# A change to a kernel

A Trainium2 kernel in raw Bass. Each change is traced through the code before it is run; then its result is given, and at the end why.

## The inputs

From the reference program:

~~~python
kernel_name = 'mk_seq_postln_d1_jaxref_r4_40f791'
~~~

The reference program's inputs, by name, type and shape:

~~~text
L0_attn_hidden_states: float32 [16, 512, 256]
L0_attn_Wq: float32 [256, 256]
L0_attn_bq: float32 [256]
L0_attn_Wk: float32 [256, 256]
L0_attn_bk: float32 [256]
L0_attn_Wv: float32 [256, 256]
L0_attn_bv: float32 [256]
L0_attn_Wo: float32 [256, 256]
L0_attn_bo: float32 [256]
L0_ffn_w_gate: float32 [704, 256]
L0_ffn_w_up: float32 [704, 256]
L0_ffn_w_down: float32 [256, 704]
~~~

## The kernel

This version passes the check below. Parts that the changes do not touch are left out, as marked.

~~~python
from contextlib import ExitStack
import concourse.bass as bass
from concourse import mybir
F32 = mybir.dt.float32
F32R = mybir.dt.float32r
BF16 = mybir.dt.bfloat16
U16 = mybir.dt.uint16
U32 = mybir.dt.uint32
I32 = mybir.dt.int32
ALU = mybir.AluOpType
ACT = mybir.ActivationFunctionType
AX_X = mybir.AxisListType.X
P = 128
T = 4
HD = 16
BLK = 16
FEPS = 1e-6
LN_EPS = 1e-5
TINY = 1e-12
SHY = 1.0 + 2.0 ** -22
NEWTON = 3
LN_OPS = 4 + 3 * NEWTON
def need(eng, sem, count):
    if not (isinstance(count, int) and count <= 0):
        eng.wait_ge(sem, count)
def layer_kernel(nc, x_tok, x_feat, Wq, bq, Wk, bk, Wv, bv, Wo, bo, w_ffn, I, out):
    D, TOK = x_feat.shape
    NT = TOK // P
    NS = NT // T
    KC = D // P
    HB = P // HD
    NH = D // HD
    NW = w_ffn.shape[0]
    IC = NW // 3
    IP = IC * P
    DC = IC // KC
    HALF = I // 2
    NB = I // BLK
    XB = D // BLK
    with ExitStack() as ctx:
        def sb(name, shape, dt=F32):
            return ctx.enter_context(nc.sbuf_tensor(name, shape, dt))
        def sem(name):
            return ctx.enter_context(nc.semaphore(name))
# ... lines 45 to 53 left out
        ident = sb("ident", [P, P])
        mask = sb("mask", [P, KC, P])
        qkv_hi = sb("qkv_hi", [P, KC, 3 * D], F32R)
        qkv_lo = sb("qkv_lo", [P, KC, 3 * D], F32R)
        bias_f = sb("bias_f", [P, 3 * D])
        bias_r = sb("bias_r", [P, 3 * D], F32R)
        ones_r = sb("ones_r", [P, P], F32R)
        wo = sb("wo", [P, KC, D])
        bo_b = sb("bo_b", [P, D])
        wf_hi = sb("wf_hi", [P, KC, NW * P], F32R)
        wf_lo = sb("wf_lo", [P, KC, NW * P], F32R)
        SCRATCH = 14400
        scratch = sb("scratch", [P, SCRATCH])
        taken = [0]
        rounded = sb("rounded", [P, 20 * KC * P], F32R)
        taken_r = [0]
        def cube_r(a, b):
            at = taken_r[0]
            taken_r[0] = at + a * b
            return rounded[:, at:at + a * b].rearrange("p (a b) -> p a b", a=a)
        def part(words, dt=F32):
            at = taken[0]
            taken[0] = at + words
            assert taken[0] <= SCRATCH
            view = scratch[:, at:at + words]
            return view if dt == F32 else view.bitcast(dt)
        def cube(a, b):
            return part(a * b).rearrange("p (a b) -> p a b", a=a)
        w_qkv = part(KC * 3 * D).rearrange("p (c n) -> p c n", c=KC)
        w_raw = part(D)
        w_xn = part(D)
        w_bf = part(D // 2, BF16)
        w_mg = part(D // 2, BF16)
        w_c = part(D // 2, BF16)
        w_g = part(D // 2, BF16)
        w_q = part(D)
        w_mx, w_sc, w_s2, w_inv = (part(XB) for _ in range(4))
        xt_raw = [cube(KC, P) for _ in range(T)]
        xt_hi = [cube_r(KC, P) for _ in range(T)]
        xt_lo = [cube_r(KC, P) for _ in range(T)]
        x_in = [part(D) for _ in range(T)]
        x_bo = [part(D) for _ in range(T)]
        qt_hi = [cube_r(KC, P) for _ in range(T)]
        qt_lo = [cube_r(KC, P) for _ in range(T)]
        c_hi = cube_r(KC, D)
        c_lo = cube_r(KC, D)
        prob = [part(2 * D) for _ in range(2)]
        feat = [part(2 * D) for _ in range(2)]
        v_sb = [part(D) for _ in range(2)]
        hmax = [part(2 * NH) for _ in range(2)]
        hsum = [part(2 * NH) for _ in range(2)]
        hrec = [part(2 * NH) for _ in range(2)]
        kv_m = cube(KC, P)
        taken[0] = taken_r[0] = 0
        xqt_hi = [cube_r(KC, P) for _ in range(2)]
        xqt_lo = [cube_r(KC, P) for _ in range(2)]
        hqt_hi = [cube_r(IC, P) for _ in range(2)]
        hqt_lo = [cube_r(IC, P) for _ in range(2)]
        gated = [part(HALF) for _ in range(2)]
        hid = [part(I) for _ in range(2)]
        hxn = [part(I) for _ in range(2)]
        hbf = [part(I // 2, BF16) for _ in range(2)]
        hmg = [part(I // 2, BF16) for _ in range(2)]
        hc = [part(I // 2, BF16) for _ in range(2)]
        hg = [part(I // 2, BF16) for _ in range(2)]
        hq = [part(IP) for _ in range(2)]
        bmx, bsc, bs2, binv = ([part(NB) for _ in range(2)] for _ in range(4))
        e_xn = [part(2 * D) for _ in range(2)]
        e_bf, e_mg, e_c, e_g = ([part(D, BF16) for _ in range(2)] for _ in range(4))
        e_mx, e_sc, e_s2, e_inv = ([part(2 * XB) for _ in range(2)] for _ in range(4))
        xq = part(T * D)
        o_t = [part(D) for _ in range(T)]
        bank = [ctx.enter_context(nc.psum_tensor(f"bank{k}", [P, 512], F32)) for k in range(6)]
        wide = ctx.enter_context(nc.psum_tensor("wide", [P, 1024], F32))
        pqk, pv = bank[0:2], bank[2:4]
        pqt, pkv = bank[4], bank[5]
        pc, po = wide[:, 0:512], wide[:, 512:1024]
        pg, pu = [bank[0], bank[2]], [bank[1], bank[3]]
        pxt, pd = bank[4], bank[5]
        ld_qkv, ld_bias, ld_wo, st_out = sem("ld_qkv"), sem("ld_bias"), sem("ld_wo"), [sem(f"st_out{k}") for k in range(T)]
        ld_w = sem("ld_w")
        ld_xt = [sem(f"ld_xt{k}") for k in range(T)]
        ld_x = [sem(f"ld_x{k}") for k in range(T)]
        consts, pads = sem("consts"), sem("pads")
        wq_hi_s, wq_lo_s, bias_s = sem("wq_hi_s"), sem("wq_lo_s"), sem("bias_s")
        w_max, w_s2s, w_invs, w_scs, w_xns, w_bfs, w_ands, w_mgs, w_cs, w_gs, w_qs, w_t, w_his, w_los = (
            sem(f"w_{k}") for k in "max s2 inv sc xn bf and mg c g q t hi lo".split())
        a_xhi, a_xlo, a_xbo, a_qk, a_qkv, a_max, a_sub, a_exp, a_v, a_sum, a_eps, a_rec, a_feat = (
            sem(f"a_{k}") for k in "xhi xlo xbo qk qkv max sub exp v sum eps rec feat".split())
        a_post, a_qhi, a_qlo, a_kvm, a_c, a_chi, a_clo, a_out, a_res, a_sm, a_nm, a_sq, a_ln, a_x1 = (
            sem(f"a_{k}") for k in "post qhi qlo kvm c chi clo out res sm nm sq ln x1".split())
# ... lines 145 to 152 left out
        block = ctx.enter_context(nc.Block())
        A_FROM, A_LOOP, A_TO = -1, (4, NS - 1), NS + 4
        B_FROM, B_LOOP, B_TO = -2, (4, NS - 2), NS + 3
        def live(i, t, ahead=0):
            return not isinstance(i, int) or 0 <= T * i + t + ahead < NT
        def live_seq(i, ahead=0, count=NS):
            return not isinstance(i, int) or 0 <= i + ahead < count
        def pair(i, t, ahead):
            return 2 * i + (t + ahead) // 2, (t + ahead) // 2 % 2
        def run(eng, first, loop, end, steps):
            for i in range(first, loop[0]):
                steps(i)
            with eng.Fori(loop[0], loop[1]) as i:
                steps(i)
            for i in range(loop[1], end):
                steps(i)
        def rows(m):
            return bass.ds(m * D, D)
        def heads(ap):
            return ap.rearrange("p (h d) -> p h d", d=HD)
        def blocks(ap):
            return ap.rearrange("p (b e) -> p b e", e=BLK)
        def over(ap, n, e=BLK):
            return ap.unsqueeze(2).broadcast_to((P, n, e))
        @block.sync
        def _(sp):
            for k, w in enumerate((Wq, Wk, Wv)):
                sp.dma_start(w_qkv[:, :, k * D:(k + 1) * D],
                             w.rearrange("(c p) n -> p c n", p=P)).then_inc(ld_qkv, 16)
            for k, b in enumerate((bq, bk, bv)):
                for row in (0, 32):
                    sp.dma_start(bias_f[row:row + 1, k * D:(k + 1) * D],
                                 b.rearrange("(a n) -> a n", a=1)).then_inc(ld_bias, 16)
            sp.dma_start(wo[:, :, :], Wo.rearrange("(c p) n -> p c n", p=P)).then_inc(ld_wo, 16)
            sp.dma_start(bo_b[:, :], bo.rearrange("(a n) -> a n", a=1).broadcast_to((P, D))).then_inc(ld_wo, 16)
            def loads(i):
                for t in range(T):
                    m = T * i + t
                    if live(i, t):
                        need(sp, a_xhi, m - T + 1)
                        need(sp, a_xlo, m - T + 1)
                        sp.dma_start(xt_raw[t],
                                     x_feat.rearrange("(c p) n -> p c n", p=P)[:, :, bass.ds(m * P, P)]
                                     ).then_inc(ld_xt[t], 16)
                    if live(i, t, -6):
                        s = (t - 6) % T
                        need(sp, a_xbo, m - 6 - T + 1)
                        sp.dma_start(x_in[s], x_tok[bass.ds((m - 6) * P, P), :]).then_inc(ld_x[s], 16)
            run(sp, 0, A_LOOP, NS + 3, loads)
            def stores(i):
                for t in range(T):
                    m = T * i + t
                    sp.wait_ge(y_o, m + 1)
                    sp.dma_start(out[bass.ds(m * P, P), :], o_t[t]).then_inc(st_out[t], 16)
            with sp.Fori(0, NS) as i:
                stores(i)
            for t in range(T):
                sp.wait_ge(st_out[t], 16 * NS)
        @block.gpsimd
        def _(pool):
# ... lines 213 to 223 left out
            pool.affine_select(out=band, in_=band, compare_op=ALU.is_ge, fill=0.0, base=0,
                               pattern=[[0, KC], [-HD, HB], [0, HD]], channel_multiplier=1).then_inc(consts, 1)
            pool.wait_ge(consts, 4)
            pool.affine_select(out=band, in_=band, compare_op=ALU.is_ge, fill=0.0, base=HD - 1,
                               pattern=[[0, KC], [HD, HB], [0, HD]], channel_multiplier=-1).then_inc(consts, 1)
            pool.wait_ge(ld_wo, 32)
            def attention(i):
                for t in range(T):
                    m = T * i + t
                    if live(i, t, -2):
                        b = t % 2
                        need(pool, a_rec, m - 1)
                        need(pool, a_post, m - 3)
                        pool.tensor_tensor(heads(feat[b]), heads(prob[b]), over(hrec[b], 2 * NH, HD),
                                           ALU.mult).then_inc(a_feat, 1)
                    if live(i, t, 2):
                        s = (t + 2) % T
                        need(pool, a_xhi, m + 3)
                        need(pool, a_qkv, m + 2 - T + 1)
                        pool.tensor_tensor(xt_lo[s], xt_raw[s], xt_hi[s].bitcast(F32),
                                           ALU.subtract).then_inc(a_xlo, 1)
                    if live(i, t, -6):
                        s = (t - 6) % T
                        need(pool, ld_x[s], 16 * (i - 1 if t >= 2 else i - 2) + 16)
                        need(pool, a_res, m - 6 - T + 1)
                        pool.tensor_tensor(x_bo[s], x_in[s], bo_b[:, :], ALU.add).then_inc(a_xbo, 1)
                    if t == 1 and live_seq(i, 0, NW):
                        need(pool, w_invs, i + 1)
                        need(pool, w_cs, i)
                        need(pool, w_bfs, i)
                        pool.tensor_tensor(blocks(w_xn), blocks(w_raw), over(w_inv, XB), ALU.mult).then_inc(w_xns, 1)
                    if t == 3 and live_seq(i, 0, NW):
                        need(pool, w_t, i)
                        need(pool, w_scs, i + 1)
                        need(pool, w_gs, i + 1)
                        pool.tensor_tensor(blocks(w_q), blocks(w_g), over(w_sc, XB), ALU.mult).then_inc(w_qs, 1)
            run(pool, A_FROM, A_LOOP, A_TO, attention)
            pool.wait_ge(a_feat, NT)
            pool.wait_ge(a_post, NT)
            pool.wait_ge(a_kvm, NS)
            pool.wait_ge(a_res, NT)
            pool.wait_ge(w_t, NW)
            pool.memset(hq[0][:, I:IP], 0.0)
            pool.memset(hq[1][:, I:IP], 0.0).then_inc(pads, 1)
            def ffn(i):
                for t in range(T):
                    m = T * i + t
                    b, b1 = t % 2, (t + 1) % 2
                    if live(i, t, -2):
                        need(pool, h_xn, m - 1)
                        need(pool, h_g, m - 3)
                        need(pool, h_mg, m - 1)
                        pool.tensor_tensor(hc[b], hxn[b], hmg[b], ALU.add).then_inc(h_c, 1)
                    if live(i, t, 2):
                        s = (t + 2) % T
                        p, e = pair(i, t, 2)
                        half = slice(t % 2 * D, (t % 2 + 1) * D)
                        scales = slice(t % 2 * XB, (t % 2 + 1) * XB)
                        need(pool, e_gs, p + 1)
                        need(pool, x_t, m + 2 - T + 1)
                        need(pool, e_scs, p + 1)
                        pool.tensor_tensor(blocks(xq[:, s * D:(s + 1) * D]), blocks(e_g[e][:, half]),
                                           over(e_sc[e][:, scales], XB), ALU.mult).then_inc(x_q, 1)
                    if live(i, t, -1):
                        need(pool, h_q, m - 2)
                        need(pool, h_c, m - 2)
                        need(pool, h_bf, m - 2)
                        need(pool, h_inv, m)
                        pool.tensor_tensor(blocks(hxn[b1]), blocks(hid[b1]), over(binv[b1], NB),
                                           ALU.mult).then_inc(h_xn, 1)
                        pool.tensor_scalar(bsc[b1], bmx[b1], 1.0 / 6.0, TINY, ALU.mult, ALU.max).then_inc(h_sc, 1)
                    if live(i, t, -2):
                        need(pool, h_sc, m - 1)
                        need(pool, h_t, m - 3)
                        need(pool, h_g, m - 1)
                        pool.tensor_tensor(blocks(hq[b][:, 0:I]), blocks(hg[b]), over(bsc[b], NB),
                                           ALU.mult).then_inc(h_q, 1)
                    if t % 2 and live(i, t, 5):
                        p, e = pair(i, t, 5)
                        need(pool, e_invs, p + 1)
                        need(pool, e_cs, p - 1)
                        need(pool, e_bfs, p - 1)
                        pool.tensor_tensor(blocks(e_xn[e]), blocks(res[:, bass.ds(p * 2 * D, 2 * D)]),
                                           over(e_inv[e], 2 * XB), ALU.mult).then_inc(e_xns, 1)
            run(pool, B_FROM, B_LOOP, B_TO, ffn)
        @block.scalar
        def _(act):
            act.wait_ge(ld_qkv, 48)
            act.activation(qkv_hi[:, :, :], w_qkv, ACT.Copy).then_inc(wq_hi_s, 1)
            def row_sums(n, norm, ready, sm):
                at = bass.ds(n + norm * NT, 1)
                need(act, sm, n)
                need(act, ready, n + 1)
                act.activation(dump[:, 0, :], res[:, rows(n)], ACT.Copy, accum_out=row_sum[:, at]).then_inc(sm, 1)
            def minus_mean(n, norm, sm, nm):
                at = bass.ds(n + norm * NT, 1)
                need(act, sm, n + 1)
                act.activation(row_nm[:, at], row_sum[:, at], ACT.Copy, scale=-1.0 / D).then_inc(nm, 1)
            def squares(n, norm, nm, sq):
                at = bass.ds(n + norm * NT, 1)
                need(act, sq, n)
                need(act, nm, n + 1)
                act.activation(dump[:, 1, :], res[:, rows(n)], ACT.Square, bias=row_nm[:, at],
                               accum_out=row_sq[:, at]).then_inc(sq, 1)
            def normalise(n, dst, ln, count, done):
                need(act, ln, count)
                act.activation(dst, res[:, rows(n)], ACT.Identity, bias=nbias[:, bass.ds(n, 1)],
                               scale=rstd[:, bass.ds(n, 1)]).then_inc(done, 1)
            def attention(i):
                for t in range(T):
                    m = T * i + t
                    b1 = (t - 1) % 2
                    if live(i, t, -1):
                        need(act, a_sub, m)
                        act.activation(prob[b1], prob[b1], ACT.Exp).then_inc(a_exp, 1)
                    if live(i, t, -1):
                        need(act, a_qkv, m)
                        need(act, a_post, m - 2)
                        act.activation(v_sb[b1], pv[b1][:, 0:D], ACT.Copy).then_inc(a_v, 1)
                    if t == 2 and live_seq(i, 0, NW):
                        need(act, w_mgs, i)
                        need(act, w_xns, i + 1)
                        act.activation(w_bf, w_xn, ACT.Copy).then_inc(w_bfs, 1)
                    if t == 2 and live_seq(i, 1, NW):
                        need(act, w_max, i + 1)
                        need(act, w_xns, i + 1)
                        act.dma_start(w_raw, w_ffn.rearrange("j p n -> (j p) n")[bass.ds((i + 1) * P, P), :]
                                      ).then_inc(ld_w, 16)
                    if live(i, t, 2):
                        s = (t + 2) % T
                        need(act, ld_xt[s], 16 * (i + 1 if t >= 2 else i) + 16)
                        need(act, a_qkv, m + 2 - T + 1)
                        act.activation(xt_hi[s], xt_raw[s], ACT.Copy).then_inc(a_xhi, 1)
                    if live(i, t, -3):
                        s = (t - 3) % T
                        need(act, a_post, m - 2)
                        need(act, a_out, m - 3 - T + 1)
                        act.activation(qt_hi[s], pqt[:, 0:KC * P].rearrange("p (c n) -> p c n", c=KC),
                                       ACT.Copy).then_inc(a_qhi, 1)
                    if t == 2 and live_seq(i, -1):
                        need(act, a_c, i)
                        need(act, a_out, T * (i - 1))
                        act.activation(c_hi[:, :, :], pc.rearrange("p (c n) -> p c n", c=KC),
                                       ACT.Copy).then_inc(a_chi, 1)
                    if t == 0 and live_seq(i, -1, NW):
                        need(act, w_t, i)
                        act.activation(wf_hi[:, :, bass.ds((i - 1) * P, P)],
                                       pc[:, 0:D].rearrange("p (c n) -> p c n", c=KC), ACT.Copy).then_inc(w_his, 1)
                    if live(i, t, -8):
                        row_sums(m - 8, 0, a_res, a_sm)
                    if live(i, t, -9):
                        minus_mean(m - 9, 0, a_sm, a_nm)
                    if live(i, t, -10):
                        squares(m - 10, 0, a_nm, a_sq)
                    if live(i, t, -16):
                        normalise(m - 16, res[:, rows(m - 16)], a_ln, LN_OPS * (i - 3), a_x1)
            run(act, A_FROM, A_LOOP, A_TO, attention)
            def ffn(i):
                for t in range(T):
                    m = T * i + t
                    b, b1 = t % 2, (t + 1) % 2
                    if live(i, t, -1):
                        need(act, gu_b, m)
                        need(act, h_b, m - 1)
                        act.activation(gated[1], pg[1][:, 0:HALF], ACT.Silu).then_inc(si_b, 1)
# ... lines 389 to 414 left out
                    if live(i, t, -1):
                        need(act, h_xn, m)
                        need(act, h_mg, m - 2)
                        act.activation(hbf[b1], hxn[b1], ACT.Copy).then_inc(h_bf, 1)
                    if live(i, t, -5):
                        minus_mean(m - 5, 1, y_sm, y_nm)
            act.wait_ge(a_feat, NT)
            act.wait_ge(a_post, NT)
            act.wait_ge(a_res, NT)
            run(act, B_FROM, B_LOOP, B_TO, ffn)
        @block.vector
        def _(dve):
            dve.wait_ge(consts, 5)
            dve.wait_ge(wq_hi_s, 1)
            dve.tensor_tensor(qkv_lo[:, :, :], w_qkv, qkv_hi[:, :, :].bitcast(F32), ALU.subtract).then_inc(wq_lo_s, 1)
# ... lines 430 to 436 left out
            def layer_norm(k, seq, norm, done, sq):
                at = bass.ds(seq * T, T)
                stat = bass.ds(seq * T + norm * NT, T)
                y = rstd[:, at]
                if k == 0:
                    need(dve, done, seq * LN_OPS)
                    need(dve, sq, T * (seq + 1))
                    op = dve.tensor_scalar(ln_v[:, :], row_sq[:, stat], 1.0 / D, LN_EPS, ALU.mult, ALU.add)
                else:
                    dve.wait_ge(done, seq * LN_OPS + k)
                    if k == 1:
                        op = dve.tensor_scalar(ln_h[:, :], ln_v[:, :].bitcast(U32), 1, None,
# ... lines 449 to 458 left out
                    else:
                        op = dve.scalar_tensor_tensor(y, ln_u[:, :], 1.5, y, ALU.add, ALU.mult)
                op.then_inc(done, 1)
            def attention(i):
                for t in range(T):
                    m = T * i + t
                    b, b1 = t % 2, (t - 1) % 2
                    def ln(k):
                        if t >= 2 and live_seq(i, -3):
                            k += 7 if t == 3 else 0
                            if k < LN_OPS:
                                layer_norm(k, i - 3, 0, a_ln, a_sq)
# ... lines 471 to 542 left out
                    if t == 2 and live_seq(i, 0, NW):
                        need(dve, w_mgs, i + 1)
                        need(dve, w_gs, i)
                        dve.tensor_tensor(w_c, w_xn, w_mg, ALU.add).then_inc(w_cs, 1)
                    if t == 0 and live_seq(i, -1, NW):
                        need(dve, w_his, i)
                        dve.tensor_tensor(wf_lo[:, :, bass.ds((i - 1) * P, P)],
                                          pc[:, 0:D].rearrange("p (c n) -> p c n", c=KC),
                                          wf_hi[:, :, bass.ds((i - 1) * P, P)].bitcast(F32),
                                          ALU.subtract).then_inc(w_los, 1)
                    if t == 2 and live_seq(i, -1):
                        need(dve, a_chi, i)
                        need(dve, a_out, T * (i - 1))
                        dve.tensor_tensor(c_lo[:, :, :], pc.rearrange("p (c n) -> p c n", c=KC),
                                          c_hi[:, :, :].bitcast(F32), ALU.subtract).then_inc(a_clo, 1)
                    ln(6)
            run(dve, A_FROM, A_LOOP, A_TO, attention)
            def ffn(i):
                for t in range(T):
                    m = T * i + t
                    b, b1 = t % 2, (t + 1) % 2
                    even, odd = t % 2 == 0, t % 2 == 1
                    def ln(k):
                        if t >= 2 and live_seq(i, -2):
                            k += 7 if t == 3 else 0
                            if k < LN_OPS:
                                layer_norm(k, i - 2, 1, y_ln, y_sq)
# ... lines 570 to 670 left out
                    if live(i, t, -1):
                        need(dve, h_and, m)
                        need(dve, h_c, m - 2)
                        need(dve, h_g, m - 2)
                        dve.tensor_scalar(hmg[b1], hbf[b1], 1.0, 96.0, ALU.max, ALU.mult).then_inc(h_mg, 1)
            run(dve, B_FROM, B_LOOP, B_TO, ffn)
        @block.tensor
        def _(pe):
            def three(dst, x_hi_ap, x_lo_ap, w_hi_ap, w_lo_ap, chunks, first=True):
                terms = [(x, w, c) for c in range(chunks)
                         for x, w in ((x_hi_ap, w_hi_ap), (x_hi_ap, w_lo_ap), (x_lo_ap, w_hi_ap))]
                for n, (x, w, c) in enumerate(terms):
                    last = pe.matmul(dst, x(c), w(c), start=first and n == 0, stop=n == len(terms) - 1)
                return last
            pe.wait_ge(consts, 3)
            pe.wait_ge(wq_lo_s, 1)
            pe.wait_ge(bias_s, 3)
            pe.wait_ge(ld_wo, 32)
            def qkv(dst, t, lo, hi):
                pe.matmul(dst, ones_r[:, :], bias_r[:, lo:hi], start=True, stop=False)
                return three(dst, lambda c: xt_hi[t][:, c, :], lambda c: xt_lo[t][:, c, :],
                             lambda c: qkv_hi[:, c, lo:hi], lambda c: qkv_lo[:, c, lo:hi], KC, first=False)
            def attention(i):
                for t in range(T):
                    m = T * i + t
                    b = t % 2
                    if live(i, t):
                        need(pe, a_xlo, m + 1)
                        need(pe, a_sub, m - 1)
                        qkv(pqk[b][:, :], t, 0, 2 * D).then_inc(a_qk, 1)
                    if live(i, t, -7):
                        s = (t - 7) % T
                        need(pe, a_qlo, m - 6)
                        need(pe, a_clo, i - 1 if t < 3 else i)
                        need(pe, a_res, m - 7)
                        three(po[:, 0:D], lambda c: qt_hi[s][:, c, :], lambda c: qt_lo[s][:, c, :],
                              lambda c: c_hi[:, c, :], lambda c: c_lo[:, c, :], KC).then_inc(a_out, 1)
                    if t == 0 and live_seq(i, -1, NW):
                        need(pe, w_qs, i)
                        need(pe, a_clo, min(i - 2, NS) if isinstance(i, int) else i - 2)
                        for c in range(KC):
                            last = pe.transpose(pc[:, c * P:(c + 1) * P], w_q[:, c * P:(c + 1) * P], ident[:, :])
                        last.then_inc(w_t, 1)
                    if t == 2 and live_seq(i, -1):
                        need(pe, a_kvm, i)
# ... lines 716 to 723 left out
                    if live(i, t, -2):
# ... lines 725 to 732 left out
                        for c in range(KC):
                            last = pe.matmul(pkv[:, c * P:(c + 1) * P], v_sb[b][:, c * P:(c + 1) * P],
                                             feat[b][:, D + c * P:D + (c + 1) * P],
                                             start=s == 0 and c == 0, stop=s == T - 1, skip_group_check=True)
                        last.then_inc(a_post, 1)
            run(pe, A_FROM, A_LOOP, A_TO, attention)
            pe.wait_ge(a_res, NT)
            pe.wait_ge(a_clo, NS)
            pe.wait_ge(a_sub, NT)
            pe.wait_ge(a_v, NT)
            pe.wait_ge(a_qlo, NT)
            pe.wait_ge(w_los, NW)
            pe.wait_ge(pads, 1)
            def gate_up(h, b):
                for dst, at in ((pg[h], 0), (pu[h], IP)):
                    cols = slice(at + h * HALF, at + (h + 1) * HALF)
                    last = three(dst[:, 0:HALF], lambda c: xqt_hi[b][:, c, :], lambda c: xqt_lo[b][:, c, :],
                                 lambda c: wf_hi[:, c, cols], lambda c: wf_lo[:, c, cols], KC)
                return last
            def down(w):
                return lambda k: w[:, k // DC, 2 * IP + (k % DC) * D:2 * IP + (k % DC + 1) * D]
            def ffn(i):
                for t in range(T):
                    m = T * i + t
                    b, b1 = t % 2, (t + 1) % 2
                    if live(i, t):
                        need(pe, x_lo, m + 1)
                        need(pe, h_a, m)
                        gate_up(0, b).then_inc(gu_a, 1)
                    if live(i, t, -3):
                        need(pe, h_q, m - 2)
                        need(pe, h_lo, m - 3)
                        for c in range(IC):
                            last = pe.transpose(wide[:, c * P:(c + 1) * P], hq[b1][:, c * P:(c + 1) * P], ident[:, :])
                        last.then_inc(h_t, 1)
                    if live(i, t, 1):
                        s = (t + 1) % T
                        need(pe, x_q, m + 2)
                        need(pe, x_lo, m + 1)
                        for c in range(KC):
                            last = pe.transpose(pxt[:, c * P:(c + 1) * P],
                                                xq[:, s * D + c * P:s * D + (c + 1) * P], ident[:, :])
                        last.then_inc(x_t, 1)
                    if live(i, t, -4):
                        need(pe, h_lo, m - 3)
                        need(pe, y_s, m - 4)
                        three(pd[:, 0:D], lambda c: hqt_hi[b][:, c, :], lambda c: hqt_lo[b][:, c, :],
                              down(wf_hi), down(wf_lo), IC).then_inc(d_s, 1)
                    if live(i, t):
                        need(pe, h_b, m)
                        gate_up(1, b).then_inc(gu_b, 1)
            run(pe, B_FROM, B_LOOP, B_TO, ffn)
_ATTN = [f"L0_attn_{n}" for n in ("Wq", "bq", "Wk", "bk", "Wv", "bv", "Wo", "bo")]
def ffn_pieces(np, gate, up, down):
    hidden, width = gate.shape
# ... lines 788 to 793 left out
def kernel(**inputs):
# ... lines 795 to 805 left out
    args = [nc.dram_tensor(n, a.shape, mybir.dt.from_np(a.dtype), kind="ExternalInput").ap()
            for n, a in arrays.items()]
    out = nc.dram_tensor("out", tokens.shape, F32, kind="ExternalOutput").ap()
# ... lines 809 to 812 left out
~~~

## The check

Each version is built for the chip and then run in the instruction-level simulator with its race detector on. The run must end, and the outputs must be finite and agree with the reference within bounds. A version can fail by a data race, a semaphore race, a deadlock, NaN or inf, wrong values, a read of memory that it has not written, or a refusal by the build. The simulator fills memory that was never written with NaN and refuses most reads of bytes that still belong to an earlier tile.

## Change 1, to the kernel above

~~~diff
--- before.py
+++ after.py
@@ -55,14 +55,13 @@
         mask = sb("mask", [P, KC, P])
         qkv_hi = sb("qkv_hi", [P, KC, 3 * D], F32R)
         qkv_lo = sb("qkv_lo", [P, KC, 3 * D], F32R)
-        bias_f = sb("bias_f", [P, 3 * D])
         bias_r = sb("bias_r", [P, 3 * D], F32R)
         ones_r = sb("ones_r", [P, P], F32R)
         wo = sb("wo", [P, KC, D])
         bo_b = sb("bo_b", [P, D])
         wf_hi = sb("wf_hi", [P, KC, NW * P], F32R)
         wf_lo = sb("wf_lo", [P, KC, NW * P], F32R)
-        SCRATCH = 14400
+        SCRATCH = 15552
         scratch = sb("scratch", [P, SCRATCH])
         taken = [0]
         rounded = sb("rounded", [P, 20 * KC * P], F32R)
@@ -80,49 +79,52 @@
         def cube(a, b):
             return part(a * b).rearrange("p (a b) -> p a b", a=a)
         w_qkv = part(KC * 3 * D).rearrange("p (c n) -> p c n", c=KC)
-        w_raw = part(D)
-        w_xn = part(D)
-        w_bf = part(D // 2, BF16)
-        w_mg = part(D // 2, BF16)
-        w_c = part(D // 2, BF16)
-        w_g = part(D // 2, BF16)
-        w_q = part(D)
-        w_mx, w_sc, w_s2, w_inv = (part(XB) for _ in range(4))
         xt_raw = [cube(KC, P) for _ in range(T)]
+        bias_f = scratch[:, taken[0]:taken[0] + 3 * D]
+        prob = [part(2 * D) for _ in range(2)]
+        feat = [part(2 * D) for _ in range(2)]
+        v_sb = [part(D) for _ in range(2)]
+        hmax, hsum, hrec = ([part(2 * NH) for _ in range(2)] for _ in range(3))
+        kv_m = cube(KC, P)
+        until_post = taken[0]
+        x_in = [part(D) for _ in range(T)]
+        until_x_in = taken[0]
+        x_bo = [part(D) for _ in range(T)]
+        until_x_bo = taken[0]
         xt_hi = [cube_r(KC, P) for _ in range(T)]
         xt_lo = [cube_r(KC, P) for _ in range(T)]
-        x_in = [part(D) for _ in range(T)]
-        x_bo = [part(D) for _ in range(T)]
         qt_hi = [cube_r(KC, P) for _ in range(T)]
         qt_lo = [cube_r(KC, P) for _ in range(T)]
         c_hi = cube_r(KC, D)
         c_lo = cube_r(KC, D)
-        prob = [part(2 * D) for _ in range(2)]
-        feat = [part(2 * D) for _ in range(2)]
-        v_sb = [part(D) for _ in range(2)]
-        hmax = [part(2 * NH) for _ in range(2)]
-        hsum = [part(2 * NH) for _ in range(2)]
-        hrec = [part(2 * NH) for _ in range(2)]
-        kv_m = cube(KC, P)
+        w_raw = part(D)
+        w_xn = part(D)
+        w_bf, w_mg, w_c, w_g = (part(D // 2, BF16) for _ in range(4))
+        w_q = part(D)
+        w_mx, w_sc, w_s2, w_inv = (part(XB) for _ in range(4))
+        e_xn = [part(2 * D) for _ in range(2)]
+        e_bf, e_mg, e_c, e_g = ([part(D, BF16) for _ in range(2)] for _ in range(4))
+        e_mx, e_sc, e_s2, e_inv = ([part(2 * XB) for _ in range(2)] for _ in range(4))
+        xq = part(T * D)
+        hc = [part(I // 2, BF16) for _ in range(2)]
+        hq = [part(IP) for _ in range(2)]
         taken[0] = taken_r[0] = 0
         xqt_hi = [cube_r(KC, P) for _ in range(2)]
         xqt_lo = [cube_r(KC, P) for _ in range(2)]
         hqt_hi = [cube_r(IC, P) for _ in range(2)]
         hqt_lo = [cube_r(IC, P) for _ in range(2)]
+        assert taken_r[0] <= 16 * KC * P
         gated = [part(HALF) for _ in range(2)]
-        hid = [part(I) for _ in range(2)]
-        hxn = [part(I) for _ in range(2)]
-        hbf = [part(I // 2, BF16) for _ in range(2)]
-        hmg = [part(I // 2, BF16) for _ in range(2)]
-        hc = [part(I // 2, BF16) for _ in range(2)]
+        hid, hxn = ([part(I) for _ in range(2)] for _ in range(2))
+        hbf, hmg = ([part(I // 2, BF16) for _ in range(2)] for _ in range(2))
+        bmx, bsc, bs2, binv = ([part(NB) for _ in range(2)] for _ in range(4))
+        assert taken[0] <= until_post
+        taken[0] = until_post
+        o_t = [part(D) for _ in range(T)]
+        assert taken[0] <= until_x_in
+        taken[0] = until_x_in
         hg = [part(I // 2, BF16) for _ in range(2)]
-        hq = [part(IP) for _ in range(2)]
-        bmx, bsc, bs2, binv = ([part(NB) for _ in range(2)] for _ in range(4))
-        e_xn = [part(2 * D) for _ in range(2)]
-        e_bf, e_mg, e_c, e_g = ([part(D, BF16) for _ in range(2)] for _ in range(4))
-        e_mx, e_sc, e_s2, e_inv = ([part(2 * XB) for _ in range(2)] for _ in range(4))
-        xq = part(T * D)
-        o_t = [part(D) for _ in range(T)]
+        assert taken[0] <= until_x_bo
         bank = [ctx.enter_context(nc.psum_tensor(f"bank{k}", [P, 512], F32)) for k in range(6)]
         wide = ctx.enter_context(nc.psum_tensor("wide", [P, 1024], F32))
         pqk, pv = bank[0:2], bank[2:4]
@@ -134,7 +136,7 @@
         ld_w = sem("ld_w")
         ld_xt = [sem(f"ld_xt{k}") for k in range(T)]
         ld_x = [sem(f"ld_x{k}") for k in range(T)]
-        consts, pads = sem("consts"), sem("pads")
+        consts = sem("consts")
         wq_hi_s, wq_lo_s, bias_s = sem("wq_hi_s"), sem("wq_lo_s"), sem("bias_s")
         w_max, w_s2s, w_invs, w_scs, w_xns, w_bfs, w_ands, w_mgs, w_cs, w_gs, w_qs, w_t, w_his, w_los = (
             sem(f"w_{k}") for k in "max s2 inv sc xn bf and mg c g q t hi lo".split())
@@ -153,19 +155,31 @@
         block = ctx.enter_context(nc.Block())
         A_FROM, A_LOOP, A_TO = -1, (4, NS - 1), NS + 4
         B_FROM, B_LOOP, B_TO = -2, (4, NS - 2), NS + 3
+        JOIN = NS + 1
         def live(i, t, ahead=0):
             return not isinstance(i, int) or 0 <= T * i + t + ahead < NT
         def live_seq(i, ahead=0, count=NS):
             return not isinstance(i, int) or 0 <= i + ahead < count
         def pair(i, t, ahead):
             return 2 * i + (t + ahead) // 2, (t + ahead) // 2 % 2
-        def run(eng, first, loop, end, steps):
-            for i in range(first, loop[0]):
-                steps(i)
-            with eng.Fori(loop[0], loop[1]) as i:
-                steps(i)
-            for i in range(loop[1], end):
-                steps(i)
+        def run(eng, attention, ffn):
+            for i in range(A_FROM, A_LOOP[0]):
+                attention(i)
+            with eng.Fori(*A_LOOP) as i:
+                attention(i)
+            for i in range(A_LOOP[1], A_TO):
+                for t in range(T):
+                    attention(i, [t])
+                    if i - JOIN >= B_FROM:
+                        ffn(i - JOIN, [t])
+            for i in range(A_TO - JOIN, B_LOOP[0]):
+                ffn(i)
+            with eng.Fori(*B_LOOP) as i:
+                ffn(i)
+            for i in range(B_LOOP[1], B_TO):
+                ffn(i)
+        def w_bank(i):
+            return pkv if isinstance(i, int) and i > NS else pc
         def rows(m):
             return bass.ds(m * D, D)
         def heads(ap):
@@ -179,12 +193,6 @@
             for k, w in enumerate((Wq, Wk, Wv)):
                 sp.dma_start(w_qkv[:, :, k * D:(k + 1) * D],
                              w.rearrange("(c p) n -> p c n", p=P)).then_inc(ld_qkv, 16)
-            for k, b in enumerate((bq, bk, bv)):
-                for row in (0, 32):
-                    sp.dma_start(bias_f[row:row + 1, k * D:(k + 1) * D],
-                                 b.rearrange("(a n) -> a n", a=1)).then_inc(ld_bias, 16)
-            sp.dma_start(wo[:, :, :], Wo.rearrange("(c p) n -> p c n", p=P)).then_inc(ld_wo, 16)
-            sp.dma_start(bo_b[:, :], bo.rearrange("(a n) -> a n", a=1).broadcast_to((P, D))).then_inc(ld_wo, 16)
             def loads(i):
                 for t in range(T):
                     m = T * i + t
@@ -198,7 +206,15 @@
                         s = (t - 6) % T
                         need(sp, a_xbo, m - 6 - T + 1)
                         sp.dma_start(x_in[s], x_tok[bass.ds((m - 6) * P, P), :]).then_inc(ld_x[s], 16)
-            run(sp, 0, A_LOOP, NS + 3, loads)
+            loads(0)
+            sp.dma_start(wo[:, :, :], Wo.rearrange("(c p) n -> p c n", p=P)).then_inc(ld_wo, 16)
+            sp.dma_start(bo_b[:, :], bo.rearrange("(a n) -> a n", a=1).broadcast_to((P, D))).then_inc(ld_wo, 16)
+            for i in range(1, A_LOOP[0]):
+                loads(i)
+            with sp.Fori(*A_LOOP) as i:
+                loads(i)
+            for i in range(A_LOOP[1], NS + 2):
+                loads(i)
             def stores(i):
                 for t in range(T):
                     m = T * i + t
@@ -226,9 +242,10 @@
             pool.wait_ge(consts, 4)
             pool.affine_select(out=band, in_=band, compare_op=ALU.is_ge, fill=0.0, base=HD - 1,
                                pattern=[[0, KC], [HD, HB], [0, HD]], channel_multiplier=-1).then_inc(consts, 1)
-            pool.wait_ge(ld_wo, 32)
-            def attention(i):
-                for t in range(T):
+            pool.memset(hq[0][:, I:IP], 0.0)
+            pool.memset(hq[1][:, I:IP], 0.0).then_inc(consts, 1)
+            def attention(i, steps=range(T)):
+                for t in steps:
                     m = T * i + t
                     if live(i, t, -2):
                         b = t % 2
@@ -244,6 +261,8 @@
                                            ALU.subtract).then_inc(a_xlo, 1)
                     if live(i, t, -6):
                         s = (t - 6) % T
+                        if isinstance(i, int) and i < A_LOOP[0]:
+                            pool.wait_ge(ld_wo, 32)
                         need(pool, ld_x[s], 16 * (i - 1 if t >= 2 else i - 2) + 16)
                         need(pool, a_res, m - 6 - T + 1)
                         pool.tensor_tensor(x_bo[s], x_in[s], bo_b[:, :], ALU.add).then_inc(a_xbo, 1)
@@ -257,18 +276,14 @@
                         need(pool, w_scs, i + 1)
                         need(pool, w_gs, i + 1)
                         pool.tensor_tensor(blocks(w_q), blocks(w_g), over(w_sc, XB), ALU.mult).then_inc(w_qs, 1)
-            run(pool, A_FROM, A_LOOP, A_TO, attention)
-            pool.wait_ge(a_feat, NT)
-            pool.wait_ge(a_post, NT)
-            pool.wait_ge(a_kvm, NS)
-            pool.wait_ge(a_res, NT)
-            pool.wait_ge(w_t, NW)
-            pool.memset(hq[0][:, I:IP], 0.0)
-            pool.memset(hq[1][:, I:IP], 0.0).then_inc(pads, 1)
-            def ffn(i):
-                for t in range(T):
+            def ffn(i, steps=range(T)):
+                for t in steps:
                     m = T * i + t
                     b, b1 = t % 2, (t + 1) % 2
+                    if isinstance(i, int) and (i, t) == (0, 0):
+                        pool.wait_ge(a_feat, NT)
+                        pool.wait_ge(a_post, NT)
+                        pool.wait_ge(a_c, NS)
                     if live(i, t, -2):
                         need(pool, h_xn, m - 1)
                         need(pool, h_g, m - 3)
@@ -305,14 +320,21 @@
                         need(pool, e_bfs, p - 1)
                         pool.tensor_tensor(blocks(e_xn[e]), blocks(res[:, bass.ds(p * 2 * D, 2 * D)]),
                                            over(e_inv[e], 2 * XB), ALU.mult).then_inc(e_xns, 1)
-            run(pool, B_FROM, B_LOOP, B_TO, ffn)
+            run(pool, attention, ffn)
         @block.scalar
         def _(act):
+            for k, b in enumerate((bq, bk, bv)):
+                for row in (0, 32):
+                    act.dma_start(bias_f[row:row + 1, k * D:(k + 1) * D],
+                                  b.rearrange("(a n) -> a n", a=1)).then_inc(ld_bias, 16)
+            act.dma_start(w_raw, w_ffn[0, :, :]).then_inc(ld_w, 16)
             act.wait_ge(ld_qkv, 48)
             act.activation(qkv_hi[:, :, :], w_qkv, ACT.Copy).then_inc(wq_hi_s, 1)
             def row_sums(n, norm, ready, sm):
                 at = bass.ds(n + norm * NT, 1)
                 need(act, sm, n)
+                if norm == 1 and isinstance(n, int) and n == 0:
+                    act.wait_ge(a_sm, NT)
                 need(act, ready, n + 1)
                 act.activation(dump[:, 0, :], res[:, rows(n)], ACT.Copy, accum_out=row_sum[:, at]).then_inc(sm, 1)
             def minus_mean(n, norm, sm, nm):
@@ -322,6 +344,8 @@
             def squares(n, norm, nm, sq):
                 at = bass.ds(n + norm * NT, 1)
                 need(act, sq, n)
+                if norm == 1 and isinstance(n, int) and n == 0:
+                    act.wait_ge(a_sq, NT)
                 need(act, nm, n + 1)
                 act.activation(dump[:, 1, :], res[:, rows(n)], ACT.Square, bias=row_nm[:, at],
                                accum_out=row_sq[:, at]).then_inc(sq, 1)
@@ -329,8 +353,8 @@
                 need(act, ln, count)
                 act.activation(dst, res[:, rows(n)], ACT.Identity, bias=nbias[:, bass.ds(n, 1)],
                                scale=rstd[:, bass.ds(n, 1)]).then_inc(done, 1)
-            def attention(i):
-                for t in range(T):
+            def attention(i, steps=range(T)):
+                for t in steps:
                     m = T * i + t
                     b1 = (t - 1) % 2
                     if live(i, t, -1):
@@ -344,7 +368,7 @@
                         need(act, w_mgs, i)
                         need(act, w_xns, i + 1)
                         act.activation(w_bf, w_xn, ACT.Copy).then_inc(w_bfs, 1)
-                    if t == 2 and live_seq(i, 1, NW):
+                    if t == 2 and live_seq(i, 0, NW) and live_seq(i, 1, NW):
                         need(act, w_max, i + 1)
                         need(act, w_xns, i + 1)
                         act.dma_start(w_raw, w_ffn.rearrange("j p n -> (j p) n")[bass.ds((i + 1) * P, P), :]
@@ -368,7 +392,7 @@
                     if t == 0 and live_seq(i, -1, NW):
                         need(act, w_t, i)
                         act.activation(wf_hi[:, :, bass.ds((i - 1) * P, P)],
-                                       pc[:, 0:D].rearrange("p (c n) -> p c n", c=KC), ACT.Copy).then_inc(w_his, 1)
+                                       w_bank(i)[:, 0:D].rearrange("p (c n) -> p c n", c=KC), ACT.Copy).then_inc(w_his, 1)
                     if live(i, t, -8):
                         row_sums(m - 8, 0, a_res, a_sm)
                     if live(i, t, -9):
@@ -377,11 +401,20 @@
                         squares(m - 10, 0, a_nm, a_sq)
                     if live(i, t, -16):
                         normalise(m - 16, res[:, rows(m - 16)], a_ln, LN_OPS * (i - 3), a_x1)
-            run(act, A_FROM, A_LOOP, A_TO, attention)
-            def ffn(i):
-                for t in range(T):
+            def ffn(i, steps=range(T)):
+                for t in steps:
                     m = T * i + t
                     b, b1 = t % 2, (t + 1) % 2
+                    if isinstance(i, int) and (i, t) == (-1, 3):
+                        act.wait_ge(a_qkv, NT)
+                        act.wait_ge(a_xlo, NT)
+                    if isinstance(i, int) and (i, t) == (0, 0):
+                        act.wait_ge(a_feat, NT)
+                        act.wait_ge(a_post, NT)
+                        act.wait_ge(a_c, NS)
+                    if isinstance(i, int) and (i, t) == (0, 3):
+                        act.wait_ge(a_out, NT)
+                        act.wait_ge(a_qlo, NT)
                     if live(i, t, -1):
                         need(act, gu_b, m)
                         need(act, h_b, m - 1)
@@ -418,10 +451,7 @@
                         act.activation(hbf[b1], hxn[b1], ACT.Copy).then_inc(h_bf, 1)
                     if live(i, t, -5):
                         minus_mean(m - 5, 1, y_sm, y_nm)
-            act.wait_ge(a_feat, NT)
-            act.wait_ge(a_post, NT)
-            act.wait_ge(a_res, NT)
-            run(act, B_FROM, B_LOOP, B_TO, ffn)
+            run(act, attention, ffn)
         @block.vector
         def _(dve):
             dve.wait_ge(consts, 5)
@@ -440,6 +470,9 @@
                 y = rstd[:, at]
                 if k == 0:
                     need(dve, done, seq * LN_OPS)
+                    if norm == 1 and isinstance(seq, int) and seq == 0:
+                        dve.wait_ge(a_ln, NS * LN_OPS)
+                        dve.wait_ge(a_x1, T)
                     need(dve, sq, T * (seq + 1))
                     op = dve.tensor_scalar(ln_v[:, :], row_sq[:, stat], 1.0 / D, LN_EPS, ALU.mult, ALU.add)
                 else:
@@ -459,8 +492,8 @@
                     else:
                         op = dve.scalar_tensor_tensor(y, ln_u[:, :], 1.5, y, ALU.add, ALU.mult)
                 op.then_inc(done, 1)
-            def attention(i):
-                for t in range(T):
+            def attention(i, steps=range(T)):
+                for t in steps:
                     m = T * i + t
                     b, b1 = t % 2, (t - 1) % 2
                     def ln(k):
@@ -547,7 +580,7 @@
                     if t == 0 and live_seq(i, -1, NW):
                         need(dve, w_his, i)
                         dve.tensor_tensor(wf_lo[:, :, bass.ds((i - 1) * P, P)],
-                                          pc[:, 0:D].rearrange("p (c n) -> p c n", c=KC),
+                                          w_bank(i)[:, 0:D].rearrange("p (c n) -> p c n", c=KC),
                                           wf_hi[:, :, bass.ds((i - 1) * P, P)].bitcast(F32),
                                           ALU.subtract).then_inc(w_los, 1)
                     if t == 2 and live_seq(i, -1):
@@ -556,11 +589,21 @@
                         dve.tensor_tensor(c_lo[:, :, :], pc.rearrange("p (c n) -> p c n", c=KC),
                                           c_hi[:, :, :].bitcast(F32), ALU.subtract).then_inc(a_clo, 1)
                     ln(6)
-            run(dve, A_FROM, A_LOOP, A_TO, attention)
-            def ffn(i):
-                for t in range(T):
+            def ffn(i, steps=range(T)):
+                for t in steps:
                     m = T * i + t
                     b, b1 = t % 2, (t + 1) % 2
+                    if isinstance(i, int) and (i, t) == (-1, 3):
+                        dve.wait_ge(a_qkv, NT)
+                        dve.wait_ge(a_xlo, NT)
+                    if isinstance(i, int) and (i, t) == (0, 0):
+                        dve.wait_ge(a_feat, NT)
+                        dve.wait_ge(a_post, NT)
+                        dve.wait_ge(a_c, NS)
+                    if isinstance(i, int) and (i, t) == (0, 3):
+                        dve.wait_ge(a_out, NT)
+                    if isinstance(i, int) and (i, t) == (0, 2):
+                        dve.wait_ge(a_res, NT)
                     even, odd = t % 2 == 0, t % 2 == 1
                     def ln(k):
                         if t >= 2 and live_seq(i, -2):
@@ -673,7 +716,7 @@
                         need(dve, h_c, m - 2)
                         need(dve, h_g, m - 2)
                         dve.tensor_scalar(hmg[b1], hbf[b1], 1.0, 96.0, ALU.max, ALU.mult).then_inc(h_mg, 1)
-            run(dve, B_FROM, B_LOOP, B_TO, ffn)
+            run(dve, attention, ffn)
         @block.tensor
         def _(pe):
             def three(dst, x_hi_ap, x_lo_ap, w_hi_ap, w_lo_ap, chunks, first=True):
@@ -690,26 +733,30 @@
                 pe.matmul(dst, ones_r[:, :], bias_r[:, lo:hi], start=True, stop=False)
                 return three(dst, lambda c: xt_hi[t][:, c, :], lambda c: xt_lo[t][:, c, :],
                              lambda c: qkv_hi[:, c, lo:hi], lambda c: qkv_lo[:, c, lo:hi], KC, first=False)
-            def attention(i):
-                for t in range(T):
+            def attention(i, steps=range(T)):
+                for t in steps:
                     m = T * i + t
                     b = t % 2
-                    if live(i, t):
-                        need(pe, a_xlo, m + 1)
-                        need(pe, a_sub, m - 1)
-                        qkv(pqk[b][:, :], t, 0, 2 * D).then_inc(a_qk, 1)
-                    if live(i, t, -7):
+                    def out_step():
                         s = (t - 7) % T
                         need(pe, a_qlo, m - 6)
                         need(pe, a_clo, i - 1 if t < 3 else i)
                         need(pe, a_res, m - 7)
                         three(po[:, 0:D], lambda c: qt_hi[s][:, c, :], lambda c: qt_lo[s][:, c, :],
                               lambda c: c_hi[:, c, :], lambda c: c_lo[:, c, :], KC).then_inc(a_out, 1)
+                    if t < 3 and live(i, t, -7):
+                        out_step()
+                    if live(i, t):
+                        need(pe, a_xlo, m + 1)
+                        need(pe, a_sub, m - 1)
+                        qkv(pqk[b][:, :], t, 0, 2 * D).then_inc(a_qk, 1)
+                    if t == 3 and live(i, t, -7):
+                        out_step()
                     if t == 0 and live_seq(i, -1, NW):
                         need(pe, w_qs, i)
                         need(pe, a_clo, min(i - 2, NS) if isinstance(i, int) else i - 2)
                         for c in range(KC):
-                            last = pe.transpose(pc[:, c * P:(c + 1) * P], w_q[:, c * P:(c + 1) * P], ident[:, :])
+                            last = pe.transpose(w_bank(i)[:, c * P:(c + 1) * P], w_q[:, c * P:(c + 1) * P], ident[:, :])
                         last.then_inc(w_t, 1)
                     if t == 2 and live_seq(i, -1):
                         need(pe, a_kvm, i)
@@ -735,14 +782,6 @@
                                              feat[b][:, D + c * P:D + (c + 1) * P],
                                              start=s == 0 and c == 0, stop=s == T - 1, skip_group_check=True)
                         last.then_inc(a_post, 1)
-            run(pe, A_FROM, A_LOOP, A_TO, attention)
-            pe.wait_ge(a_res, NT)
-            pe.wait_ge(a_clo, NS)
-            pe.wait_ge(a_sub, NT)
-            pe.wait_ge(a_v, NT)
-            pe.wait_ge(a_qlo, NT)
-            pe.wait_ge(w_los, NW)
-            pe.wait_ge(pads, 1)
             def gate_up(h, b):
                 for dst, at in ((pg[h], 0), (pu[h], IP)):
                     cols = slice(at + h * HALF, at + (h + 1) * HALF)
@@ -751,10 +790,23 @@
                 return last
             def down(w):
                 return lambda k: w[:, k // DC, 2 * IP + (k % DC) * D:2 * IP + (k % DC + 1) * D]
-            def ffn(i):
-                for t in range(T):
+            def ffn(i, steps=range(T)):
+                for t in steps:
                     m = T * i + t
                     b, b1 = t % 2, (t + 1) % 2
+                    if isinstance(i, int) and (i, t) == (-1, 3):
+                        pe.wait_ge(a_qlo, NT)
+                    if isinstance(i, int) and (i, t) == (0, 0):
+                        pe.wait_ge(a_sub, NT)
+                        pe.wait_ge(a_v, NT)
+                        pe.wait_ge(w_los, 2 * IC)
+                    if isinstance(i, int) and (i, t) == (0, 3):
+                        pe.wait_ge(a_res, NT)
+                        pe.wait_ge(a_clo, NS)
+                        pe.wait_ge(w_los, NS)
+                        pe.wait_ge(consts, 6)
+                    if isinstance(i, int) and (i, t) == (1, 0):
+                        pe.wait_ge(w_los, NW)
                     if live(i, t):
                         need(pe, x_lo, m + 1)
                         need(pe, h_a, m)
@@ -781,7 +833,7 @@
                     if live(i, t):
                         need(pe, h_b, m)
                         gate_up(1, b).then_inc(gu_b, 1)
-            run(pe, B_FROM, B_LOOP, B_TO, ffn)
+            run(pe, attention, ffn)
 _ATTN = [f"L0_attn_{n}" for n in ("Wq", "bq", "Wk", "bk", "Wv", "bv", "Wo", "bo")]
 def ffn_pieces(np, gate, up, down):
     hidden, width = gate.shape
~~~

### Trace

1. The diff, in order.
 - `bias_f` becomes a view of scratch. `SCRATCH` goes 14400 to 15552, and both phase layouts are rearranged.
 - `pads` is dropped and `consts` takes its place.
 - `run` interleaves the attention tail with the first `ffn` iterations through `JOIN`. `w_bank` moves late weight transposes to `pkv`.
 - sync: the bias loads leave, `wo` and `bo_b` load after `loads(0)`, and the last load index drops to NS+1.
 - gpsimd: `hq` pads are set early, the `ld_wo` wait moves, and the phase barrier becomes a wait at (0,0).
 - scalar: bias loads and the first `w_raw` load come first. There are waits for `dump`, and step waits at (-1,3), (0,0), (0,3).
 - vector: waits in `layer_norm` and at (-1,3), (0,0), (0,2), (0,3).
 - tensor: `out_step` precedes `qkv` for t<3, and the barrier is split over (-1,3), (0,0), (0,3), (1,0).

2. Sizes. `pc` has 512 columns viewed as KC x D, so D=256, KC=2, NH=16, XB=16. `taken_r[0] <= 16*KC*P` = 4096 against 1024 + 4·IC·128 allows IC=6, so NW=18 and IP=768. Weight index 17 is handled at i=18, and the tail ends at NS+3, which fits NS=16, NT=64. These values are inferred, since `kernel` is partly left out.

3. Scratch, in words. `w_qkv` 0-1536, `xt_raw` -2560, `prob` -3584, `feat` -4608, `v_sb` -5120, h* -5312, `kv_m` -5568 (`until_post`), `x_in` -6592, `x_bo` -7616, w_* -8960, e_* -12288, `xq` -13312. With I=704, `hc` ends at 14016 and `hq` at 15552, exactly `SCRATCH`. Second layout: `gated` 704, `hid`+`hxn` 2816, `hbf`+`hmg` 1408, b* 352: 5280, below 5568. `o_t` ends at 6592, the limit. `hg` ends at 7296, below 7616. Every assert holds.

4. SBUF bytes per partition after the change: ident 512, mask 1024, qkv 12288, bias_r 3072, ones 512, wo 2048, bo_b 1024, wf 36864, scratch 62208, rounded 20480, giving 140032. If `res` is NT·D words, 65536 more; `dump` 2048 and small rows about 2048 give about 209.7 thousand. The Trainium skill gives about 208 KiB usable, 212992. The declarations are left out, so this is only an estimate; it fits, and growth is 1536 bytes.

5. Does `bias_f` (2560-3328) collide with `prob[0]`? `bias_f` is filled by scalar DMAs counted on `ld_bias`. Its readers are in left-out vector lines. `prob` comes after `a_qk`, and the tensor engine first does `pe.wait_ge(bias_s, 3)`. A `prob` write therefore follows the bias work.

6. First weight load. `act.dma_start(w_raw, w_ffn[0, :, :])` adds 16. At i=-1 the new `live_seq(i, 0, NW)` is false, so the old first load is not repeated. At i=0 the load of index 1 waits for `w_max` 1 and `w_xns` 1. The total remains 18 loads, and `w_raw` overlays nothing.

7. `loads(0)` has only non-positive waits and does not block. `wo` and `bo_b` follow, and the tensor engine still waits for `ld_wo` 32. The first `x_bo` is at (1,2), inside the integer iterations that wait for `ld_wo`. The last `x_in`, n=63, is at m=69, i=17; `range(..., NS + 2)` includes 17.

8. `consts`: the pool waits for 4, the last select makes 5, and the second pad memset makes 6. Could `dve.wait_ge(consts, 5)` be met by the memset? Both increments come from gpsimd in issue order, and the Trainium skill calls its queue strict FIFO (per core), with completion joined over all cores. The sixth cannot stand in for the fifth. Pad words 704-768 of each `hq` belong to nobody else, and the transpose at (0,3) waits for 6.

9. `run`: the tail is i=15..19, paired with ffn i-17 = -2..2. Then `range(3, 4)` gives ffn 3, and Fori starts at 4. No iteration is skipped or doubled. All engines use the same order: attention(i,t), then ffn(i-17,t).

10. `rounded`: `xqt` 0-1024 overlays `xt_hi`; its first write is at (-1,3), after `a_qkv` 64 and `a_xlo` 64 on scalar and vector. `hqt_hi` 1024-2560 and `hqt_lo` 2560-4096 overlay `xt_lo`, `qt_hi`, `qt_lo`. The first write follows the transpose at (0,3), with `a_out` 64. Last `a_out`: m=70, attention(17,2), ahead of ffn(0,3). Scalar also waits for `a_qlo`. `c_hi`/`c_lo` start at 4096 and are free of overlap.

11. Scratch below 5568 is overwritten from (0,0). Pool, scalar and vector each wait for `a_feat` 64, `a_post` 64, `a_c` 16. The last of these arise at attention (16,1), (16,1), (16,2), all before i=17. `prob` and `hrec` are covered by `a_feat`, `feat` and `v_sb` by `a_post`, `kv_m` by `a_c`. `hg` over `x_bo` is guarded by `a_res` 64 at (0,2).

12. Can vector's own wait for `a_res` at (0,2) hang? The last output matmul is at attention(17,2). The vector line incrementing `a_res` is left out. If it runs at that lag, it precedes ffn(0,2). Scalar's `row_sums(m - 8, ...)` one step later agrees with this lag. `o_t` over `x_in` follows the same count, since `a_res` follows `a_xbo`, which follows the read.

13. PSUM. gate/up on banks 0-3 at (0,0) wait for `a_sub` and `a_v`. `pxt` over `pqt` at (-1,3) waits for `a_qlo` 64. `wide` at (0,3) waits for `a_res`, `a_clo`, `w_los` 16. Weight index 15 is the last in `pc` (i=16), and it makes exactly `w_los` 16. Indices 16 and 17 go to `pkv`: attention(16,2) already waited for `a_kvm` 16. At i=18 the overwrite of index 16's result waits for `w_qs` 18, which needs `w_gs` 18; the vector work for that comes after `w_los` 17 on that engine. `pd` first appears at (1,0), after `w_los` 18, made in attention(18,0) ahead of ffn(1,0).

14. Late `wf_hi`/`wf_lo` writes run beside `gate_up`. Columns 2048-2304 are written, 0-1536 read, in each chunk. The bytes are disjoint, and `down` waits for 18.

15. `out_step` before `qkv` for t<3 waits for `a_clo` i-1, made in the preceding iteration at t=2, and `a_res` m-7. Neither needs the `qkv` of token m. At t=3 the order stays, so its `a_clo` i still protects the next transpose into `pc`.

16. `dump`: norm-0 sums end at (17,3), squares at (18,1). Norm 1 trails to ffn(1,·), which is i=18, with explicit `a_sm` and `a_sq` waits; the exact step is left out. `layer_norm` norm 1, seq 0 runs at ffn(2,2), i=19. The 16·13=208 `a_ln` increments finish at i=18, and `a_x1` 4 long before. Shared `ln_v` and `rstd` are protected.

17. Weighing: no printed line breaks. The riskiest access is the weight transpose into `pkv` next to `pd`, closed by `pe.wait_ge(w_los, NW)` at (1,0). Remaining doubt lies in left-out vector steps and the space estimate. The forecast is a pass.

Verdict before the run: it passes the check (chance of passing: 79 in 100).

### Result

The version passed the check.

## Why change 1 passed

A near version deadlocked:

~~~text
DeadlockException: Deadlock detected!
simulate(): machine quiescent with 20 timeline(s) still parked — deadlock:
  The program has branches, so an instruction said to be still to come may never run.
  Core 0: DVE is stuck at I-3914 (EventSemaphore, just before kernel.py:514): ld_w (Sem107) is 272 and must be >= 288. Everything found on this core that adds to it has run; ACT I-1833 (DMACopy, kernel.py:374) is the 
~~~

From that version to this one:

~~~diff
--- before.py
+++ after.py
@@ -369,5 +369,5 @@
                         need(act, w_xns, i + 1)
                         act.activation(w_bf, w_xn, ACT.Copy).then_inc(w_bfs, 1)
-                    if t == 2 and live_seq(i) and live_seq(i, 1, NW):
+                    if t == 2 and live_seq(i, 0, NW) and live_seq(i, 1, NW):
                         need(act, w_max, i + 1)
                         need(act, w_xns, i + 1)
@@ -473,5 +473,5 @@
                     if norm == 1 and isinstance(seq, int) and seq == 0:
                         dve.wait_ge(a_ln, NS * LN_OPS)
-                        dve.wait_ge(a_x1, NT)
+                        dve.wait_ge(a_x1, T)
                     need(dve, sq, T * (seq + 1))
                     op = dve.tensor_scalar(ln_v[:, :], row_sq[:, stat], 1.0 / D, LN_EPS, ALU.mult, ALU.add)
~~~

The place most easily broken is the count of `w_raw` loads. The new `act.dma_start(w_raw, w_ffn[0, :, :])` supplies index 0, so the loop must skip i=-1 yet still fetch indices 1 to 17. The passing line `live_seq(i, 0, NW) and live_seq(i, 1, NW)` is true for i=0 to 16: 17 loads, 18 with the first, and `ld_w` reaches 288.

The near version wrote `live_seq(i)`, whose default is `count=NS`. With NS=16 that stops at i=15: 16 loop loads plus one make 17, or 272. That is the message exactly: `ld_w` "is 272 and must be >= 288", with DVE stuck and every known adder already run. The integer tail carries the weight pipeline beyond the last attention sequence, so at i=16 only the bound tells the two versions apart. The vector wait itself is in left-out lines, but its target fixes 18 loads.

The rule comes from the code: `live_seq` bounds by its `count` argument, and a `wait_ge` whose last increment is never issued cannot pass. The message confirms it.

The trace in hindsight. The forecast was right. Step 6's "The total remains 18 loads" recounts to one first load plus i=0 to 16, or 288 on `ld_w`. It did not try the tempting bound NS. 

The size guess in step 2 (NS=16, NW=18) is now supported by 272 and 288. Steps 2 and 4 rested on inferred shapes and missing declarations. Steps 5, 12, 13 and 16 leaned partly on left-out vector or scalar lines. The pass settles that the build accepts the space and that the simulator found no deadlock or race at the join. It says nothing of a run on the chip.

To carry over. When a prefetch's first load is moved out of a software-pipelined loop and a guard is added to skip the early trip, check which count the guard defaults to, and sum the increments to the last waiter's target.
